# A change to a kernel

A Trainium2 kernel in raw Bass. Each change is traced through the code before it is run; then its result is given, and at the end why.

## The inputs

From the reference program:

~~~python
kernel_name = 'mk_xattn_ffn_d1_seqx_r8_363d4e'
~~~

The reference program's inputs, by name, type and shape:

~~~text
x: float32 [8, 128, 128]
ctx_1024: float32 [8, 128, 128]
L0_xattn_Wq: float32 [128, 128]
L0_xattn_bq: float32 [128]
L0_xattn_Wk: float32 [128, 128]
L0_xattn_bk: float32 [128]
L0_xattn_Wv: float32 [128, 128]
L0_xattn_bv: float32 [128]
L0_xattn_Wo: float32 [128, 128]
L0_xattn_bo: float32 [128]
L0_ffn_wq: float32 [128, 128]
L0_ffn_wk: float32 [128, 128]
L0_ffn_wv: float32 [128, 128]
L0_ffn_wo: float32 [128, 128]
L0_ffn_w1: float32 [128, 512]
L0_ffn_w2: float32 [512, 128]
L0_ffn_w3: float32 [128, 512]
L0_ffn_attn_norm_w: float32 [128]
L0_ffn_ff_norm_w: float32 [128]
L0_ffn_moe_norm_w: float32 [128]
L0_ffn_router_w: float32 [128, 8]
L0_ffn_ew1: float32 [8, 128, 128]
L0_ffn_ew2: float32 [8, 128, 128]
L0_ffn_ew3: float32 [8, 128, 128]
~~~

## The kernel

This version passes the check below. Parts that the changes do not touch are left out, as marked.

~~~python
from contextlib import ExitStack
import concourse.bass as bass
from concourse import mybir
F32 = mybir.dt.float32
F32R = mybir.dt.float32r
BF16 = mybir.dt.bfloat16
ALU = mybir.AluOpType
ACT = mybir.ActivationFunctionType
AX_X = mybir.AxisListType.X
P = 128
D = 128
H = 16
DK = D // H
FF = 512
NE = 8
EH = 128
EPS = 1e-5
SCALE = 1.0 / float(DK) ** 0.5
MASKED = -1e30
TERMS = 3
# ... lines 21 to 29 stand in the diff
ROWS = ("bv", "bo", "attn_w", "ff_w", "moe_w")
def build(nc, x, ctxT, proj_a, proj_b, row_vectors, gate, up_, down, out):
    B = x.shape[0]
    NI = 2 * B
    NP = B // 2
    NC = B // 4
    NJ = FF // P + NE
    ND = FF // P
    with ExitStack() as ctx:
# ... lines 39 to 44 left out
        x_sb = sb("x_sb", [P, B, D])
        xn = sb("xn", [P, B, D])
        x2 = sb("x2", [P, B, D])
        xn2 = sb("xn2", [P, B, D])
        hh = xn
        xh = sb("xh", [P, B, D])
# ... lines 51 to 54 left out
        hT = ctxT_sb[:, 0:4 * P].rearrange("p (a n) -> p a n", a=2)
# ... lines 56 to 59 left out
        q_parts = sb("q_parts", [P, 2, TERMS, 2 * P], BF16)
        k_parts = sb("k_parts", [P, 2, 2 * TERMS - 1, 2 * P], BF16)
        q_stack = sb("q_stack", [P, NP, H, 2 * P], BF16)
        k_stack = sb("k_stack", [P, NP, H, 2 * P], BF16)
        v_aug = sb("v_aug", [P, B, H, DK + 1])
# ... lines 65 to 83 left out
        ones_row = sb("ones_row", [2, 2 * P], BF16)
        ident = sb("ident", [P, P])
        ident_bf = sb("ident_bf", [P, P], BF16)
        causal_bf = sb("causal_bf", [P, P], BF16)
# ... lines 88 to 95 left out
        rows = {name: rows_sb[:, n, :] for n, name in enumerate(ROWS)}
        gate_w = sb("gate_w", [P, NJ * P])
        up_w = sb("up_w", [P, NJ * P])
# ... lines 99 to 102 left out
        down_w = sb("down_w", [P, NJ, D])
        logits = sb("logits", [P, B, NE])
        rt = sb("rt", [P, 6, 4, NE])
        rmx = sb("rmx", [P, 2, 4])
        cmp = sb("cmp", [P, 2, 4, NE, NE])
        before = sb("before", [P, NE, NE])
# ... lines 109 to 113 left out
        late = q_stack[:, 0, :, :].rearrange("p h n -> p (h n)").bitcast(F32)
# ... lines 115 to 119 left out
        o_ps = pb("o_ps", [P, 4 * P])
        oT_ps = pb("oT_ps", [P, 4 * P])
        m_ps = pb("m_ps", [P, 4 * P])
        f_ps = pb("f_ps", [P, 4 * P])
# ... lines 124 to 126 left out
        scratch = nc.dram_tensor("parts_dram", (2 * NP, 1 + TERMS, P, TERMS * 2 * P), BF16, kind="Internal").ap()
# ... lines 128 to 131 left out
        ld_rows = sem("ld_rows")
        ld_up = sem("ld_up")
        ld_down = sem("ld_down")
        consts = sem("consts")
        c_zero = sem("c_zero")
        row_set = sem("row_set")
        k_ones = sem("k_ones")
        ones_set = sem("ones_set")
# ... lines 140 to 143 left out
        ln1_ready = sem("ln1_ready")
        xbo_ready = sem("xbo_ready")
# ... lines 146 to 155 left out
        q_split = sem("q_split")
        k_split = sem("k_split")
        k_wrap = sem("k_wrap")
        q_out = sem("q_out")
        k_out = sem("k_out")
        stack = [sem(f"stack{f}") for f in range(2 * NP)]
        v_ps = sem("v_ps")
        v_ready = sem("v_ready")
# ... lines 164 to 169 left out
        maxrow_ready = sem("maxrow_ready")
        maxrow_in = [sem("maxrow_in0"), sem("maxrow_in1")]
        sk_ready = sem("sk_ready")
# ... lines 173 to 180 left out
        onT_sb = sem("onT_sb")
        wo_ready = sem("wo_ready")
        wo_read = sem("wo_read")
        st2 = sem("st2")
        ss_a = sem("ss_a")
        rr_a = sem("rr_a")
        awn_done = sem("awn_done")
        h_ready = sem("h_ready")
        hT_psr = sem("hT_psr")
        hT_sb = sem("hT_sb")
        hsplit = sem("hsplit")
        xh_ready = sem("xh_ready")
        wsplit = sem("wsplit")
        rt_shift = sem("rt_shift")
        rt_exp = sem("rt_exp")
# ... lines 196 to 211 left out
        stored = sem("stored")
# ... lines 213 to 216 left out
        def in_stack(b):
            return b // 2, slice(P * (b % 2), P * (b % 2 + 1))
        def front_of(slot):
            if slot in (1, 3):
                return 2 + slot // 2
            p, odd = divmod(slot - 2 - LAG_POST, 2)
            return NP + p if not odd and 0 <= p < NP else None
        def hfront_of(slot):
            p, odd = divmod(slot - B - GAP - 2 - LAG_POST, 2)
            return p if not odd and 0 <= p < NP else None
        def router_of(slot):
            for c in range(NC):
# ... lines 229 to 242 stand in the diff
            return m_ps if f < 2 else f_ps
        S = NI + GAP
        PE_EARLY = {(S + 1, 1): 0, (S + 2, 0): 1, (S + 2, 2): 2, (S + 3, 0): 3, (S + 3, 2): 4, (S + 4, 0): 5,
                    (S + 4, 2): 6}
        ACT_EARLY = {(S + 1, 3): 0, (S + 2, 1): 1, (S + 2, 3): 2, (S + 3, 1): 3, (S + 3, 3): 4, (S + 4, 1): 5,
                     (S + 4, 3): 6}
        DVE_EARLY = {(S + 2, 1): 0, (S + 2, 2): 1, (S + 3, 1): 2, (S + 3, 2): 3, (S + 4, 1): 4, (S + 4, 2): 5}
        def bank(q):
            return slice(4 * P * (q % 2), 4 * P * (q % 2 + 1))
        block = ctx.enter_context(nc.Block())
        @block.sync
        def _(sp):
            x_v = x.rearrange("b s d -> s b d")
            sp.dma_start(x_sb[:, 0:2, :], x_v[:, 0:2, :]).then_inc(ld_x[0], 16)
# ... lines 257 to 306 stand in the diff
                    b = 4 * c + 2 * t
                    sp.dma_start(out.rearrange("b s d -> s b d")[:, b:b + 2, :], y_out[:, b:b + 2, :])\
                        .then_inc(stored, 16)
            sp.wait_ge(stored, 16 * 2 * NC)
        @block.gpsimd
        def _(pool):
            chain = [0]
            def link(ins):
                chain[0] += 1
                ins.then_inc(pool_chain, 1)
                pool.wait_ge(pool_chain, chain[0])
# ... lines 318 to 320 left out
            pool.affine_select(out=ident[:, :], in_=ident[:, :], compare_op=ALU.not_equal, fill=1.0, base=0,
                               pattern=[[-1, P]], channel_multiplier=1).then_inc(consts, 1)
# ... lines 323 to 327 left out
            def split_k(f):
                pool.wait_ge(k_sb, f + 1)
                if f >= 2:
                    pool.wait_ge(k_out, 16 * (f - 1))
                s, r, t = qk[:, f % 2, 1], resid[:, 1], k_parts[:, f % 2]
                link(pool.tensor_tensor(r, s, t[:, 0], ALU.subtract))
                pool.tensor_scalar(t[:, 1], r, 1.0, 0.0, ALU.mult, ALU.add).then_inc(k_split, 1)
                pool.wait_ge(k_split, 2 * f + 1)
                pool.tensor_tensor(t[:, 2], r, t[:, 1], ALU.subtract).then_inc(k_split, 1)
            def split_x(f):
                pool.wait_ge(xnT_sb, f + 1)
                c, src = pair_cols(f - NP), inT[:, f % 2, :]
                link(pool.tensor_scalar(xn2T_hi[:, c], src, 1.0, 0.0, ALU.mult, ALU.add))
                pool.tensor_tensor(xn2T_lo[:, c], src, xn2T_hi[:, c].bitcast(F32), ALU.subtract)\
                    .then_inc(xsplit, 1)
            def split_h(p):
                pool.wait_ge(hT_sb, p + 1)
                c = pair_cols(p)
                link(pool.tensor_scalar(hT_hi[:, c], hT[:, p % 2], 1.0, 0.0, ALU.mult, ALU.add))
                pool.tensor_tensor(hT_lo[:, c], hT[:, p % 2], hT_hi[:, c].bitcast(F32), ALU.subtract)\
# ... lines 348 to 353 stand in the diff
                        .then_inc(wsplit, 1)
            def rstd2(b):
                pool.wait_ge(ln2_stats, b + 1)
                pool.tensor_tensor(rstd[:, 1, b:b + 1], ve[:, 1, b:b + 1], half_neg[:, b:b + 1], ALU.pow)\
                    .then_inc(ln2_rstd, 1)
            def rms(kind, t):
                link(pool.tensor_scalar(ms[:, kind, t], ss[:, kind, t], 1.0 / D, EPS, ALU.mult, ALU.add))
                return pool.tensor_tensor(rr[:, kind, t], ms[:, kind, t], half_neg[:, t], ALU.pow)
            def mask(i, q):
                pool.wait_ge(exp_done, NQ * i + q + 1)
# ... lines 364 to 420 stand in the diff
                for t in range(4):
                    pool.wait_ge(y1_mul, 4 * c + t + 1)
                    pool.tensor_tensor(y1[:, t, :], y1[:, t, :], xh[:, 4 * c + t, :], ALU.add)\
                        .then_inc(y1_ready, 1)
                for t in range(0, 4, 2):
                    pool.wait_ge(ss_m, 4 * c + t + 2)
                    rms(2, slice(4 * c + t, 4 * c + t + 2)).then_inc(rr_m, 1)
        @block.scalar
        def _(act):
            act.dma_start(pa[:, :], proj_a).then_inc(ld_pa, 16)
            act.dma_start(rows_sb[:, :, :].rearrange("p r d -> p (r d)"),
                          bass.AP(tensor=row_vectors.tensor, offset=row_vectors.offset,
                                  ap=[[0, P], [1, len(ROWS) * D]])).then_inc(ld_rows, 16)
            act.dma_start(pb_[:, :], proj_b).then_inc(ld_pb, 16)
            def evac_xnT(f):
                act.wait_ge(xnT_ps, f + 1)
                if f >= 2:
                    act.wait_ge(v_ps, f - 1)
                if f >= NP + 2:
                    act.wait_ge(xsplit, f - NP - 1)
                act.copy(inT[:, f % 2, :], f_ps[:, 0:2 * P]).then_inc(xnT_sb, 1)
# ... lines 442 to 447 left out
            def evac_k(f):
                act.wait_ge(k_ps if f < 2 else q_ps, f + 1)
                if f >= 2:
                    act.wait_ge(k_split, 2 * (f - 1))
                    act.wait_ge(k_wrap, f - 1)
                    act.wait_ge(k_out, 16 * (f - 1))
                evac_part(f, 1, front_k_ps(f), bk_sb, k_parts[:, f % 2, 0]).then_inc(k_sb, 1)
            def evac_q(f):
                act.wait_ge(q_ps, f + 1)
                if f >= 2:
                    act.wait_ge(q_split, f - 1)
                    act.wait_ge(q_out, 16 * (f - 1))
                evac_part(f, 0, f_ps[:, 0:2 * P], bq_sb, q_parts[:, f % 2, 0]).then_inc(q_sb, 1)
            def exps(i, q):
                act.wait_ge(sk_ready, NQ * i + q + 1)
                if i >= 2:
                    act.wait_ge(pv_done, NQ * (i - 1))
                act.activation(probs[:, i % 2, QH * P * q:QH * P * (q + 1)], s_kq[:, bank(q)], ACT.Exp,
                               scale=SCALE).then_inc(exp_done, 1)
            def take_maxrow(i):
                act.wait_ge(maxT_ready, i + 1)
                if i >= 2:
                    act.wait_ge(maxrow_in[i % 2], 16 * (i // 2))
                act.copy(maxrow[:, i % 2, :], m_ps[0:2 * H, 0:P]).then_inc(maxrow_ready, 1)
            def evac_o(i):
                act.wait_ge(pv_done, NQ * (i + 1))
                if i >= 2:
                    act.wait_ge(oT_ready, 2 * (i - 1))
                act.copy(o_sb[:, i % 2, :], o_ps[:, :]).then_inc(o_out, 1)
            def evac_onT(i):
                act.wait_ge(onT_ready, i + 1)
                if i >= 2:
                    act.wait_ge(wo_ready, i - 1)
                act.copy(o_normT[:, i % 2, :], m_ps[:, 0:P]).then_inc(onT_sb, 1)
            def attn_out(i):
# ... lines 483 to 485 left out
                    act.wait_ge(awn_done, b - 1)
                act.copy(aw[:, i % 2, :], m_ps[:, 0:P]).then_inc(wo_read, 1)
                act.wait_ge(wo_read, i + 1)
# ... lines 489 to 500 stand in the diff
                    act.wait_ge(g_ready, J - 1)
                act.activation(sil[:, J % 2, :], hu_ps[J % 2][:, 0:4 * P], ACT.Silu).then_inc(silu_done, 1)
            def square(kind, src, done, c, t):
                if 4 * c + t:
                    act.wait_ge(done, 4 * c + t)
                act.activation(junk[:, :], src[:, t, :], ACT.Square,
                               accum_out=ss[:, kind, 4 * c + t:4 * c + t + 1]).then_inc(done, 1)
            def moe_squares(c):
                act.wait_ge(ss_f, 4 * (c + 1))
                for t in range(4):
                    act.wait_ge(acc_step, 4 * (NE * (c + 1) - 1) + t + 1)
                    square(2, moe, ss_m, c, t)
            def ff_block(J):
                c, j = divmod(J, NJ)
# ... lines 515 to 517 left out
                if j == ND + 1:
                    act.wait_ge(dense_ready, c + 1)
                    if c:
                        act.wait_ge(y1_mul, 4 * c)
                    act.copy(f_sb[:, :, :].rearrange("p t d -> p (t d)"), d_ps[:, :]).then_inc(dense_sb, 1)
                    act.wait_ge(dense_sb, c + 1)
# ... lines 524 to 567 stand in the diff
        @block.tensor
        def _(pe):
            def need(sems, count):
                for s in sems:
                    pe.wait_ge(s, count)
            def front_in(f):
                if f == 1:
                    pe.wait_ge(q_sb, 1)
                if f >= 2:
                    pe.wait_ge(v_ready, f)
                src = xn if f < NP else xn2
                pe.wait_ge(ln1_ready if f < NP else ln2_ready, 2 * (f % NP) + 2)
# ... lines 580 to 582 left out
            def front_k(f):
# ... lines 584 to 591 left out
                w, src = (wts["wkT"], ctxT_sb[:, pair_cols(f)]) if f < NP else (wts["fwk"], inT[:, f % 2, :])
                pe.matmul(front_k_ps(f), w[:, :], src, start=True, stop=True).then_inc(k_ps, 1)
            def front_q(f):
                pe.wait_ge(xnT_sb, f + 1)
                w = wts["wqT"] if f < NP else wts["fwq"]
                pe.matmul(f_ps[:, 0:2 * P], w[:, :], inT[:, f % 2, :], start=True, stop=True).then_inc(q_ps, 1)
            def front_v(f):
# ... lines 599 to 605 left out
                for t in range(2):
                    src = ctxT_sb[:, cols(2 * f + t)] if f < NP else inT[:, f % 2, cols(t)]
# ... lines 608 to 613 left out
            def scores_for_max(i, q):
                u = NQ * i + q
                if q == 0 and i % 2 == 0:
                    pe.wait_ge(stack[i // 2], 16 * 2 * TERMS)
# ... lines 618 to 622 left out
                if causal:
                    pe.matmul(o, ident_bf[:, :],
                              causal_bf[:, :].rearrange("p (a k) -> p a k", a=1).broadcast_to([P, QH, P]),
                              start=True, stop=False, skip_group_check=True)
                for n in range(QH):
                    h = QH * q + n
# ... lines 629 to 642 stand in the diff
                u = NQ * i + q
                if u == 0:
                    pe.wait_ge(k_ones, 16)
# ... lines 646 to 651 left out
                for n in range(QH):
                    h = QH * q + n
                    mm = pe.matmul(o[:, cols(n)], k_stack[0:SROWS + 2, p, h, c], q_stack[0:SROWS + 2, p, h, c],
                                   start=True, stop=True)
                mm.then_inc(sk_ready, 1)
            def probs_v(i, q):
                b, u = i % B, NQ * i + q
                if u == 0:
                    pe.wait_ge(ones_set, 2)
                if q == 0:
                    pe.wait_ge(v_ready, i // 2 + 1)
                if q == 0 and i >= 1:
                    pe.wait_ge(o_out, i)
                if i >= B:
                    pe.wait_ge(masked, u - NQ * B + 1)
                else:
                    pe.wait_ge(exp_done, u + 1)
                for n in range(QH):
                    h = QH * q + n
                    mm = pe.matmul(o_ps[32 * n:32 * n + DK + 1, cols(q)], v_aug[:, b, h, :],
                                   probs[:, i % 2, cols(h)], start=True, stop=True)
                mm.then_inc(pv_done, 1)
            def o_transpose(i, half):
                pe.wait_ge(o_out, i + 1)
                if i == 0:
                    pe.wait_ge(k_sb, 2)
                if i >= 1:
                    pe.wait_ge(on_ready, i)
# ... lines 680 to 694 stand in the diff
                pe.wait_ge(v_ready, 2 * NP)
                if p >= 1:
                    pe.wait_ge(hT_sb, p)
                pe.wait_ge(h_ready, 2 * p + 2)
                for t in range(2):
                    mm = pe.transpose(f_ps[:, cols(t)], hh[:, 2 * p + t, :], ident[:, :])
                mm.then_inc(hT_psr, 1)
            pe.wait_ge(consts, 1)
            front_in(0)
            front_k(0)
            front_q(0)
# ... lines 706 to 710 left out
            pe.wait_ge(consts, 3)
# ... lines 712 to 741 left out
            def down_expert(c, e):
                k = NE * c + e
                pe.wait_ge(g_ready, NJ * c + ND + e + 1)
                if k < 2:
                    pe.wait_ge((on_ready, wo_read)[k], NI)
                else:
                    pe.wait_ge(acc_step, 4 * (k - 1))
                for t in range(4):
                    mm = pe.matmul(e_ps[k % 2][:, cols(t)], g_exp[:, k % 2, cols(t)], down_w[:, ND + e, :],
                                   start=True, stop=True)
                mm.then_inc(down_ready, 1)
            def ff_block(J):
                c, j = divmod(J, NJ)
                up(J)
                if c and j == 0:
                    down_expert(c - 1, NE - 1)
                if j == ND:
                    down_dense(c)
# ... lines 760 to 795 stand in the diff
        @block.vector
        def _(dve):
            chain = [0]
            def link(ins):
                chain[0] += 1
                ins.then_inc(dve_chain, 1)
                dve.wait_ge(dve_chain, chain[0])
            def ln1_stats(p):
                dve.wait_ge(ld_x[min(p, 1)], 16)
                for b in (2 * p, 2 * p + 1):
                    link(dve.bn_stats(stats[:, 0, b, :], x_sb[:, b, :]))
                    dve.bn_aggr(mv[:, 0, b, :], stats[:, 0, b, :]).then_inc(ln_stats, 1)
            def ln1_apply(p):
                dve.wait_ge(ln_rstd, p + 1)
                for b in (2 * p, 2 * p + 1):
                    dve.tensor_scalar(xn[:, b, :], x_sb[:, b, :], mv[:, 0, b, 0:1], rstd[:, 0, b:b + 1],
                                      ALU.subtract, ALU.mult).then_inc(ln1_ready, 1)
            def split_q(f, step):
# ... lines 814 to 827 left out
            def wrap_k(f):
                dve.wait_ge(k_split, 2 * f + 1)
                if f >= 2:
                    dve.wait_ge(k_out, 16 * (f - 1))
                dve.tensor_copy(k_parts[:, f % 2, TERMS:], k_parts[:, f % 2, 0:TERMS - 1]).then_inc(k_wrap, 1)
            def take_v(f):
                dve.wait_ge(v_ps, f + 1)
                b = 2 * (f % NP)
                src = front_v_ps(f)[:, 0:2 * P].rearrange("p (b h d) -> p b h d", b=2, h=H)
                dst = v_aug[:, b:b + 2, :, 0:DK]
                if f < NP:
                    if f == 0:
                        dve.wait_ge(ld_rows, 16)
                    for t in range(2):
                        ins = dve.tensor_tensor(dst[:, t], src[:, t],
# ... lines 843 to 848 left out
            def maxima(i, q):
                dve.wait_ge(sq_ready, NQ * i + q + 1)
                dve.tensor_reduce(negmax[:, i % 2, QH * q:QH * (q + 1)],
                                  s_qk[:, bank(q)].rearrange("p (h k) -> p h k", h=QH), AX_X, ALU.max,
                                  negate=True).then_inc(max_done, 1)
            def split_max(i, part):
# ... lines 855 to 863 left out
            def reciprocal(i):
# ... lines 865 to 867 left out
            def normalise(i):
# ... lines 869 to 875 left out
            def residual(b):
                dve.wait_ge(wo_ready, b + 1)
                dve.wait_ge(xbo_ready, b + 1)
                dve.tensor_tensor(x2[:, b, :], m_ps[:, 0:P], x_sb[:, b, :], ALU.add).then_inc(wo_read, 1)
            def ln2_stats_step(b, step):
                if step == 0:
                    dve.wait_ge(wo_read, b + 1)
                    dve.bn_stats(stats[:, 1, b, :], x2[:, b, :]).then_inc(st2, 1)
                if step == 1:
                    dve.wait_ge(st2, 2 * b + 1)
                    dve.bn_aggr(mv[:, 1, b, :], stats[:, 1, b, :]).then_inc(st2, 1)
                if step == 2:
                    dve.wait_ge(st2, 2 * b + 2)
                    dve.tensor_scalar(ve[:, 1, b:b + 1], mv[:, 1, b, 1:2], EPS, None, ALU.add)\
                        .then_inc(ln2_stats, 1)
            def ln2_apply(b):
# ... lines 892 to 898 stand in the diff
                    .then_inc(awn_done, 1)
                dve.wait_ge(awn_done, b + 1)
                dve.tensor_tensor(hh[:, b, :], awn[:, b % 2, :], xn2[:, b, :], ALU.add).then_inc(h_ready, 1)
            def route_shift(c):
                lg = logits[:, 4 * c:4 * c + 4, :]
                dve.wait_ge(v_ready, NP + 2 * c + 2)
                if c:
                    dve.wait_ge(rt_shift, c)
                link(dve.tensor_reduce(rmx[:, 0, :], lg, AX_X, ALU.max))
                dve.tensor_tensor(rt[:, 2 + c], lg, wide(rmx[:, 0, :]), ALU.subtract).then_inc(rt_shift, 1)
            def wide(v):
                return v.rearrange("p (t a) -> p t a", a=1).broadcast_to([P, 4, NE])
            def route_gates(c):
                dve.wait_ge(rt_exp, c + 1)
                if c:
                    dve.wait_ge(gates_ready, c)
                dve.wait_ge(consts, 4)
# ... lines 916 to 930 left out
            def gated(J):
                c, j = divmod(J, NJ)
                dve.wait_ge(silu_done, J + 1)
                if j < ND:
# ... lines 935 to 938 left out
                    dst = g_dense[:, j, :]
                else:
# ... lines 941 to 945 left out
                    dst = g_exp[:, k % 2, :]
                dve.tensor_tensor(dst, sil[:, J % 2, :], hu_ps[J % 2][:, 4 * P:8 * P], ALU.mult)\
                    .then_inc(g_ready, 1)
            def add_expert(c, e):
# ... lines 950 to 955 left out
                for t in range(4):
                    g = gates[:, 4 * c + t, e:e + 1]
                    src = e_ps[k % 2][:, cols(t)]
# ... lines 959 to 977 left out
            def ff_block(J):
# ... lines 979 to 986 left out
                if j == ND + 4:
                    if c == 0:
                        dve.wait_ge(xh_ready, B)
                    dve.wait_ge(rr_f, c + 1)
                    if c:
                        dve.wait_ge(y_ready, 4 * c)
                    for t in range(4):
                        dve.scalar_tensor_tensor(out=y1[:, t, :], in0=f_sb[:, t, :],
# ... lines 995 to 1013 stand in the diff
            ln1_stats(3)
# ... lines 1015 to 1061 stand in the diff
            finish(NC - 1)
def kernel(**inputs):
    import numpy as _np
    import concourse.bacc as _bacc
# ... lines 1066 to 1069 left out
    xa = {n: a["L0_xattn_" + n] for n in ("Wq", "bq", "Wk", "bk", "Wv", "bv", "Wo", "bo")}
# ... lines 1071 to 1087 left out
    args = [nc.dram_tensor(name, v.shape, _mybir.dt.from_np(v.dtype), kind="ExternalInput").ap()
# ... lines 1089 to 1093 left out
~~~

## The check

Each version is built for the chip and then run in the instruction-level simulator with its race detector on. The run must end, and the outputs must be finite and agree with the reference within bounds. A version can fail by a data race, a semaphore race, a deadlock, NaN or inf, wrong values, a read of memory that it has not written, or a refusal by the build. The simulator fills memory that was never written with NaN and refuses most reads of bytes that still belong to an earlier tile.

## Change 1, to the kernel above

~~~diff
--- before.py
+++ after.py
@@ -21,9 +21,7 @@
 SROWS = TERMS * TERMS * DK
 QH = 4
 NQ = H // QH
-FRONT_IN, FRONT_QK, FRONT_V = 2, 3, 0
-LAG_EXP, LAG_POST = 2, 4
-LAG_PV = 4 * LAG_EXP + 2
+LAG_POST = 4
 GAP = 1
 PROJ_A = ("wqT", "wkT", "bq", "bk")
 PROJ_B = ("wvT", "woT", "fwq", "fwk", "fwv", "fwo", "router")
@@ -229,14 +227,29 @@
                 if slot == 2 + LAG_POST + 4 * c + 3:
                     return c
             return None
-        SLOTS = NI + GAP + LAG_POST + 1
+        SLOTS = NI + GAP + LAG_POST + 2
         def item_at(slot):
             if 0 <= slot < B:
                 return slot
             return slot - GAP if B + GAP <= slot < NI + GAP else None
-        def quarter_at(unit):
-            i = item_at(unit // NQ)
-            return None if i is None else (i, unit % NQ)
+        def cross_at(slot, odd=None):
+            i = item_at(slot)
+            return i if i is not None and i < B and odd in (None, i % 2) else None
+        def self_at(slot):
+            i = item_at(slot)
+            return i if i is not None and i >= B else None
+        def self_front_of(slot):
+            f = front_of(slot)
+            return f if f is not None and f >= NP else None
+        def at(stage, which, *args):
+            if which is not None:
+                stage(which, *args)
+        def early(table, slot, place):
+            return table.get((slot - NI - GAP, place))
+        PE_EARLY = {(1, 1): 0, (2, 0): 1, (2, 2): 2, (3, 0): 3, (3, 2): 4, (4, 0): 5, (4, 2): 6}
+        ACT_EARLY = {(1, 1): 0, (2, 0): 1, (2, 1): 2, (3, 0): 3, (3, 1): 4, (4, 0): 5, (4, 1): 6}
+        DVE_EARLY = {(2, 0): 0, (2, 1): 1, (3, 0): 2, (3, 1): 3, (4, 0): 4, (4, 1): 5}
+        WEIGHTS = {(2, 0): 0, (2, 1): 1, (2, 2): 2, (4, 0): 3, (4, 1): 4, (4, 2): 5, (5, 0): 6, (5, 1): 7, (5, 2): 8, (7, 0): 9, (7, 1): 10, (7, 2): 11}
         def front_k_ps(f):
             return oT_ps[:, 0:2 * P] if f < 2 else f_ps[:, 2 * P:4 * P]
         def front_v_ps(f):
@@ -257,50 +270,64 @@
             sp.dma_start(ctxT_sb[:, 0:4 * P], ctxT[:, 0:4 * P]).then_inc(ld_ctx[0], 16)
             sp.dma_start(x_sb[:, 2:B, :], x_v[:, 2:B, :]).then_inc(ld_x[1], 16)
             sp.dma_start(ctxT_sb[:, 4 * P:], ctxT[:, 4 * P:]).then_inc(ld_ctx[1], 16)
-            def store_parts(f):
-                q, k = q_parts[:, f % 2], k_parts[:, f % 2]
+            def store_q(f):
+                sp.wait_ge(q_split, f + 1)
+                sp.dma_start(scratch[f, 0], q_parts[:, f % 2].rearrange("p t n -> p (t n)")).then_inc(q_out, 16)
+            def store_k(f):
+                k = k_parts[:, f % 2]
                 rotations = bass.AP(tensor=k.tensor, offset=k.offset,
                                     ap=[list(k.ap[0]), [2 * P, TERMS], [1, TERMS * 2 * P]])
-                sp.wait_ge(q_split, f + 1)
-                sp.dma_start(scratch[f, 0], q.rearrange("p t n -> p (t n)")).then_inc(q_out, 16)
                 sp.wait_ge(k_split, 2 * (f + 1))
                 sp.wait_ge(k_wrap, f + 1)
                 sp.dma_start(scratch[f, 1:].rearrange("s p m -> p s m"), rotations).then_inc(k_out, 16)
-            def load_stack(f):
-                p = f % NP
+            def load_rows(f, s, dst, src):
+                r = slice(s * TERMS * DK, (s + 1) * TERMS * DK)
+                sp.dma_start(dst[r, f % NP, :, :], src.rearrange("(h d) (t n) -> (d t) h n", h=H, t=TERMS))\
+                    .then_inc(stack[f], 16)
+            def load_q(f):
                 if f >= NP:
                     sp.wait_ge(sk_ready, NQ * (2 * (f - NP) + 2))
-                for stored, dst, src in ((q_out, q_stack, [0] * TERMS), (k_out, k_stack, range(1, 1 + TERMS))):
-                    sp.wait_ge(stored, 16 * (f + 1))
-                    for s in range(TERMS):
-                        r = slice(s * TERMS * DK, (s + 1) * TERMS * DK)
-                        sp.dma_start(dst[r, p, :, :],
-                                     scratch[f, src[s]].rearrange("(h d) (t n) -> (d t) h n", h=H, t=TERMS))\
-                            .then_inc(stack[f], 16)
+                sp.wait_ge(q_out, 16 * (f + 1))
+                for s in range(TERMS):
+                    load_rows(f, s, q_stack, scratch[f, 0])
+            def load_k(f):
+                if f >= NP:
+                    sp.wait_ge(sk_ready, NQ * (2 * (f - NP) + 2))
+                sp.wait_ge(k_out, 16 * (f + 1))
+                for s in range(TERMS):
+                    load_rows(f, s, k_stack, scratch[f, 1 + s])
+            def load_weights(n):
+                dst, src, done = ((gate_w[:, :], gate, ld_up), (up_w[:, :], up_, ld_up),
+                                  (down_w[:, :, :].rearrange("p j d -> p (j d)"), down, ld_down))[n]
+                sp.dma_start(dst, src).then_inc(done, 16)
+            def set_ones(_):
+                sp.wait_ge(row_set, 1)
+                sp.dma_start(k_stack[SROWS:SROWS + 2, :, :, :].rearrange("r p h n -> r (p h) n"),
+                             ones_row[:, :].rearrange("r (a n) -> r a n", a=1).broadcast_to([2, NP * H, 2 * P]))\
+                    .then_inc(k_ones, 16)
             def maxrows(i):
                 sp.wait_ge(maxrow_ready, i + 1)
                 p, c = in_stack(i % B)
                 sp.dma_start(q_stack[SROWS:SROWS + 2, p, :, c], maxrow[:, i % 2, :])\
                     .then_inc(maxrow_in[i % 2], 16)
-            store_parts(0)
-            load_stack(0)
-            sp.wait_ge(row_set, 1)
-            sp.dma_start(k_stack[SROWS:SROWS + 2, :, :, :].rearrange("r p h n -> r (p h) n"),
-                         ones_row[:, :].rearrange("r (a n) -> r a n", a=1).broadcast_to([2, NP * H, 2 * P]))\
-                .then_inc(k_ones, 16)
-            store_parts(1)
-            load_stack(1)
+            store_q(0)
+            store_k(0)
+            load_q(0)
+            load_k(0)
+            set_ones(0)
+            store_q(1)
+            store_k(1)
+            load_q(1)
+            load_k(1)
             for n in range(SLOTS):
-                if item_at(n - 1) is not None:
-                    maxrows(item_at(n - 1))
-                if n == 1:
-                    sp.dma_start(gate_w[:, :], gate).then_inc(ld_up, 16)
-                    sp.dma_start(up_w[:, :], up_).then_inc(ld_up, 16)
-                if n == 3:
-                    sp.dma_start(down_w[:, :, :].rearrange("p j d -> p (j d)"), down).then_inc(ld_down, 16)
-                if front_of(n - 1) is not None:
-                    store_parts(front_of(n - 1))
-                    load_stack(front_of(n - 1))
+                at(maxrows, item_at(n - 1))
+                at(load_weights, {1: 0}.get(n))
+                at(load_weights, {1: 1}.get(n))
+                at(load_weights, {3: 2}.get(n))
+                at(store_q, front_of(n - 1))
+                at(store_k, front_of(n - 1))
+                at(load_q, front_of(n - 1))
+                at(load_k, front_of(n - 1))
             for c in range(NC):
                 for t in range(2):
                     sp.wait_ge(y_ready, 4 * c + 2 * t + 2)
@@ -348,6 +375,8 @@
                     .then_inc(hsplit, 1)
             def split_weights(j):
                 c = cols(j)
+                if j == 0:
+                    pool.wait_ge(ld_up, 32)
                 for w, hi, lo in ((gate_w, gate_hi, gate_lo), (up_w, up_hi, up_lo)):
                     link(pool.tensor_scalar(hi[:, c], w[:, c], 1.0, 0.0, ALU.mult, ALU.add))
                     pool.tensor_tensor(lo[:, c], w[:, c], hi[:, c].bitcast(F32), ALU.subtract)\
@@ -364,57 +393,54 @@
                 v = probs[:, i % 2, QH * P * q:QH * P * (q + 1)].rearrange("p (h q) -> p h q", h=QH)
                 pool.affine_select(out=v, in_=v, compare_op=ALU.is_ge, fill=0.0, base=0,
                                    pattern=[[0, QH], [1, P]], channel_multiplier=-1).then_inc(masked, 1)
+            def more_constants(_):
+                link(pool.memset(ident_bf[:, :], 0.0))
+                pool.affine_select(out=ident_bf[:, :], in_=ident_bf[:, :], compare_op=ALU.not_equal, fill=1.0,
+                                   base=0, pattern=[[-1, P]], channel_multiplier=1).then_inc(consts, 1)
+                link(pool.memset(causal_bf[:, :], 0.0))
+                pool.affine_select(out=causal_bf[:, :], in_=causal_bf[:, :], compare_op=ALU.is_ge, fill=MASKED,
+                                   base=0, pattern=[[-1, P]], channel_multiplier=1).then_inc(consts, 1)
+                link(pool.memset(before[:, :, :], 1.0))
+                pool.affine_select(out=before[:, :, :], in_=before[:, :, :], compare_op=ALU.is_gt, fill=0.0,
+                                   base=0, pattern=[[1, NE], [-1, NE]], channel_multiplier=0).then_inc(consts, 1)
+            def add_bo(p):
+                if p == 0:
+                    pool.wait_ge(ld_rows, 16)
+                pool.wait_ge(ln1_ready, 2 * p + 2)
+                for b in (2 * p, 2 * p + 1):
+                    pool.tensor_tensor(x_sb[:, b, :], x_sb[:, b, :], rows["bo"][:, :], ALU.add)\
+                        .then_inc(xbo_ready, 1)
+            def rstd_a(i):
+                pool.wait_ge(ss_a, i - B + 1)
+                rms(0, slice(i - B, i - B + 1)).then_inc(rr_a, 1)
+            def add_x2(i):
+                pool.wait_ge(h_ready, i - B + 1)
+                pool.tensor_tensor(xh[:, i - B, :], x2[:, i - B, :], hh[:, i - B, :], ALU.add).then_inc(xh_ready, 1)
             rstd1(0)
             split_k(0)
             rstd1(1)
             split_k(1)
-            link(pool.memset(ident_bf[:, :], 0.0))
-            pool.affine_select(out=ident_bf[:, :], in_=ident_bf[:, :], compare_op=ALU.not_equal, fill=1.0,
-                               base=0, pattern=[[-1, P]], channel_multiplier=1).then_inc(consts, 1)
-            link(pool.memset(causal_bf[:, :], 0.0))
-            pool.affine_select(out=causal_bf[:, :], in_=causal_bf[:, :], compare_op=ALU.is_ge, fill=MASKED,
-                               base=0, pattern=[[-1, P]], channel_multiplier=1).then_inc(consts, 1)
-            link(pool.memset(before[:, :, :], 1.0))
-            pool.affine_select(out=before[:, :, :], in_=before[:, :, :], compare_op=ALU.is_gt, fill=0.0,
-                               base=0, pattern=[[1, NE], [-1, NE]], channel_multiplier=0).then_inc(consts, 1)
+            more_constants(0)
             rstd1(2)
             rstd1(3)
-            pool.wait_ge(ld_rows, 16)
-            for p in range(NP):
-                pool.wait_ge(ln1_ready, 2 * p + 2)
-                for b in (2 * p, 2 * p + 1):
-                    pool.tensor_tensor(x_sb[:, b, :], x_sb[:, b, :], rows["bo"][:, :], ALU.add)\
-                        .then_inc(xbo_ready, 1)
-            weights_left = list(range(NJ))
+            add_bo(0)
+            add_bo(1)
+            add_bo(2)
+            add_bo(3)
             for n in range(SLOTS):
-                f, i, j = front_of(n), item_at(n - LAG_EXP), item_at(n - LAG_POST)
-                late = item_at(n - LAG_POST - 1)
-                own_mask = i is not None and i >= B
-                if own_mask:
-                    for q in range(NQ):
-                        mask(i, q)
-                if f is not None:
-                    split_k(f)
-                if j is not None and j < B:
-                    rstd2(j)
-                if j is not None and j >= B:
-                    pool.wait_ge(ss_a, j - B + 1)
-                    rms(0, slice(j - B, j - B + 1)).then_inc(rr_a, 1)
-                if f is not None and f >= NP:
-                    split_x(f)
-                if n == 2:
-                    pool.wait_ge(ld_up, 32)
-                if n >= 2 and f is None:
-                    for _ in range(3):
-                        if weights_left:
-                            split_weights(weights_left.pop(0))
-                if late is not None and late >= B:
-                    b = late - B
-                    pool.wait_ge(h_ready, b + 1)
-                    pool.tensor_tensor(xh[:, b, :], x2[:, b, :], hh[:, b, :], ALU.add).then_inc(xh_ready, 1)
-                p = hfront_of(n)
-                if p is not None:
-                    split_h(p)
+                at(mask, self_at(n - 2), 0)
+                at(mask, self_at(n - 2), 1)
+                at(mask, self_at(n - 2), 2)
+                at(split_k, front_of(n))
+                at(mask, self_at(n - 2), 3)
+                at(rstd2, cross_at(n - 4))
+                at(rstd_a, self_at(n - 4))
+                at(split_x, self_front_of(n))
+                at(split_weights, WEIGHTS.get((n, 0)))
+                at(split_weights, WEIGHTS.get((n, 1)))
+                at(split_weights, WEIGHTS.get((n, 2)))
+                at(add_x2, self_at(n - 5))
+                at(split_h, hfront_of(n))
             for c in range(NC):
                 pool.wait_ge(ss_f, 4 * (c + 1))
                 rms(1, slice(4 * c, 4 * c + 4)).then_inc(rr_f, 1)
@@ -489,12 +515,15 @@
                 act.activation(junk[:, :], aw[:, i % 2, :], ACT.Square, accum_out=ss[:, 0, b:b + 1])\
                     .then_inc(ss_a, 1)
                 act.wait_ge(ss_a, b + 1)
-            evac_xnT(0)
-            evac_k(0)
-            evac_q(0)
-            evac_k(1)
-            evac_xnT(1)
-            evac_q(1)
+            def evac_hT(p):
+                act.wait_ge(hT_psr, p + 1)
+                if p >= 2:
+                    act.wait_ge(hsplit, p - 1)
+                act.copy(hT[:, p % 2, :], f_ps[:, 0:2 * P]).then_inc(hT_sb, 1)
+            def route_exp(c):
+                act.wait_ge(rt_shift, c + 1)
+                act.activation(rt[:, 4 + c].rearrange("p t e -> p (t e)"),
+                               rt[:, 2 + c].rearrange("p t e -> p (t e)"), ACT.Exp).then_inc(rt_exp, 1)
             def silu(J):
                 act.wait_ge(up_ready, J + 1)
                 if J >= 2:
@@ -524,44 +553,28 @@
                     act.wait_ge(*((ss_m, 4 * c) if c else (ss_a, B)))
                     for t in range(4):
                         square(1, f_sb, ss_f, c, t)
+            evac_xnT(0)
+            evac_k(0)
+            evac_q(0)
+            evac_k(1)
+            evac_xnT(1)
+            evac_q(1)
             for n in range(SLOTS):
-                f, i, j = front_of(n), item_at(n - LAG_EXP), item_at(n - LAG_POST)
-                pv, p = item_at(n - LAG_EXP - 1), hfront_of(n)
-                if i is not None:
-                    exps(i, 0)
-                if pv is not None:
-                    evac_o(pv)
-                if item_at(n - 1) is not None:
-                    take_maxrow(item_at(n - 1))
-                if i is not None:
-                    exps(i, 1)
-                if (n, 1) in ACT_EARLY:
-                    ff_block(ACT_EARLY[n, 1])
-                if j is not None:
-                    evac_onT(j)
-                if i is not None:
-                    exps(i, 2)
-                if f is not None:
-                    evac_xnT(f)
-                if j is not None and j >= B:
-                    attn_out(j)
-                if i is not None:
-                    exps(i, 3)
-                if f is not None:
-                    evac_k(f)
-                    evac_q(f)
-                if p is not None:
-                    act.wait_ge(hT_psr, p + 1)
-                    if p >= 2:
-                        act.wait_ge(hsplit, p - 1)
-                    act.copy(hT[:, p % 2, :], f_ps[:, 0:2 * P]).then_inc(hT_sb, 1)
-                c = router_of(n)
-                if c is not None:
-                    act.wait_ge(rt_shift, c + 1)
-                    act.activation(rt[:, 4 + c].rearrange("p t e -> p (t e)"),
-                                   rt[:, 2 + c].rearrange("p t e -> p (t e)"), ACT.Exp).then_inc(rt_exp, 1)
-                if (n, 3) in ACT_EARLY:
-                    ff_block(ACT_EARLY[n, 3])
+                at(exps, item_at(n - 2), 0)
+                at(take_maxrow, item_at(n - 1))
+                at(evac_xnT, front_of(n))
+                at(evac_o, item_at(n - 3))
+                at(exps, item_at(n - 2), 1)
+                at(ff_block, early(ACT_EARLY, n, 0))
+                at(evac_onT, item_at(n - 4))
+                at(evac_k, front_of(n))
+                at(evac_q, front_of(n))
+                at(exps, item_at(n - 2), 2)
+                at(attn_out, self_at(n - 4))
+                at(exps, item_at(n - 2), 3)
+                at(evac_hT, hfront_of(n))
+                at(route_exp, router_of(n))
+                at(ff_block, early(ACT_EARLY, n, 1))
             for J in range(len(ACT_EARLY), NC * NJ):
                 ff_block(J)
             moe_squares(NC - 1)
@@ -629,14 +642,11 @@
                     mm = pe.matmul(o[:, n], q_stack[0:SROWS, p, h, c], k_stack[0:SROWS, p, h, c],
                                    start=not causal, stop=True, skip_group_check=causal)
                 mm.then_inc(sq_ready, 1)
-            def max_transpose(n, i):
+            m_read = [(v_ready, 2)]
+            def max_transpose(i):
                 pe.wait_ge(neg_split, i + 1)
-                if i == 0:
-                    pe.wait_ge(v_ready, 2)
-                if i >= 1:
-                    pe.wait_ge(maxrow_ready, i)
-                if item_at(n - 1 - LAG_POST) is not None:
-                    pe.wait_ge(wo_read, item_at(n - 1 - LAG_POST) + 1)
+                pe.wait_ge(*m_read.pop())
+                m_read.append((maxrow_ready, i + 1))
                 pe.matmul(m_ps[0:2 * H, 0:P], neg_parts[:, i % 2].rearrange("p t h -> p (t h)"), ident_bf[:, :],
                           start=True, stop=True).then_inc(maxT_ready, 1)
             def scores_for_exp(i, q):
@@ -680,15 +690,17 @@
                 for g in (2 * half, 2 * half + 1):
                     mm = pe.transpose(oT_ps[:, cols(g)], o_sb[:, i % 2, cols(g)], ident[:, :])
                 mm.then_inc(oT_ready, 1)
-            def on_transpose(n, i):
+            def on_transpose(i):
                 pe.wait_ge(on_ready, i + 1)
-                if item_at(n - 1) is not None:
-                    pe.wait_ge(maxrow_ready, item_at(n - 1) + 1)
-                if i >= 1:
-                    pe.wait_ge(wo_read, i)
+                pe.wait_ge(*m_read.pop())
+                m_read.append((onT_sb, i + 1))
                 pe.transpose(m_ps[:, 0:P], o_norm[:, i % 2, :], ident[:, :]).then_inc(onT_ready, 1)
             def project_o(i):
                 pe.wait_ge(onT_sb, i + 1)
+                if m_read[-1][0] is not onT_sb:
+                    pe.wait_ge(*m_read[-1])
+                m_read.pop()
+                m_read.append((wo_read, i + 1))
                 pe.matmul(m_ps[:, 0:P], o_normT[:, i % 2, :], (wts["woT"] if i < B else wts["fwo"])[:, :],
                           start=True, stop=True).then_inc(wo_ready, 1)
             def h_transpose(p):
@@ -760,36 +772,31 @@
                 if j > ND:
                     down_expert(c, j - ND - 1)
             for n in range(SLOTS):
-                f, j, ot = front_of(n), item_at(n - LAG_POST), item_at(n - LAG_EXP - 1)
-                for q in range(NQ):
-                    sq, sk, pv = (quarter_at(NQ * n + q - lag) for lag in (0, NQ * LAG_EXP, LAG_PV))
-                    if pv is not None and pv[1] == NQ - 1:
-                        probs_v(*pv)
-                    if sq is not None:
-                        scores_for_max(*sq)
-                    if q == 1 and item_at(n - 1) is not None:
-                        max_transpose(n, item_at(n - 1))
-                    if q == 2 and j is not None:
-                        on_transpose(n, j)
-                    if q == 3 and j is not None:
-                        project_o(j)
-                    if sk is not None:
-                        scores_for_exp(*sk)
-                    if pv is not None and pv[1] != NQ - 1:
-                        probs_v(*pv)
-                    if q == FRONT_V and front_of(n - 1) is not None:
-                        front_v(front_of(n - 1))
-                    if q == FRONT_IN and f is not None:
-                        front_in(f)
-                    if q == FRONT_QK and f is not None:
-                        front_k(f)
-                        front_q(f)
-                    if q >= 2 and ot is not None:
-                        o_transpose(ot, q - 2)
-                    if q == 2 and hfront_of(n) is not None:
-                        h_transpose(hfront_of(n))
-                    if (n, q) in PE_EARLY:
-                        ff_block(PE_EARLY[n, q])
+                at(scores_for_max, item_at(n), 0)
+                at(scores_for_exp, item_at(n - 2), 0)
+                at(probs_v, item_at(n - 3), 2)
+                at(max_transpose, item_at(n - 1))
+                at(front_in, front_of(n))
+                at(ff_block, early(PE_EARLY, n, 0))
+                at(probs_v, item_at(n - 3), 3)
+                at(scores_for_max, item_at(n), 1)
+                at(scores_for_exp, item_at(n - 2), 1)
+                at(front_k, front_of(n))
+                at(front_q, front_of(n))
+                at(on_transpose, item_at(n - 4))
+                at(ff_block, early(PE_EARLY, n, 1))
+                at(scores_for_max, item_at(n), 2)
+                at(scores_for_exp, item_at(n - 2), 2)
+                at(probs_v, item_at(n - 2), 0)
+                at(o_transpose, item_at(n - 3), 0)
+                at(project_o, item_at(n - 4))
+                at(h_transpose, hfront_of(n))
+                at(ff_block, early(PE_EARLY, n, 2))
+                at(scores_for_max, item_at(n), 3)
+                at(scores_for_exp, item_at(n - 2), 3)
+                at(probs_v, item_at(n - 2), 1)
+                at(o_transpose, item_at(n - 3), 1)
+                at(front_v, front_of(n))
             for J in range(len(PE_EARLY), NC * NJ):
                 ff_block(J)
             down_expert(NC - 1, NE - 1)
@@ -892,7 +899,8 @@
                 dve.wait_ge(ln2_rstd, b + 1)
                 dve.tensor_scalar(xn2[:, b, :], x2[:, b, :], mv[:, 1, b, 0:1], rstd[:, 1, b:b + 1],
                                   ALU.subtract, ALU.mult).then_inc(ln2_ready, 1)
-            def attn_norm(b):
+            def attn_norm(i):
+                b = i - B
                 dve.wait_ge(rr_a, b + 1)
                 dve.scalar_tensor_tensor(out=awn[:, b % 2, :], in0=aw[:, b % 2, :], scalar=rr[:, 0, b:b + 1],
                                          in1=rows["attn_w"][:, :], op0=ALU.mult, op1=ALU.mult)\
@@ -995,19 +1003,27 @@
                                                  scalar=rr[:, 1, 4 * c + t:4 * c + t + 1],
                                                  in1=rows["ff_w"][:, :], op0=ALU.mult, op1=ALU.mult)\
                             .then_inc(y1_mul, 1)
+            def set_ones_row(_):
+                dve.memset(ones_row[:, :], 1.0).then_inc(row_set, 1)
+            def set_ones_columns(_):
+                dve.memset(v_aug[:, :, :, DK:DK + 1], 1.0).then_inc(ones_set, 1)
+            def clear_o(_):
+                dve.memset(o_ps[:, :], 0.0).then_inc(ones_set, 1)
             ln1_stats(0)
-            dve.memset(ones_row[:, :], 1.0).then_inc(row_set, 1)
+            set_ones_row(0)
             ln1_apply(0)
-            dve.memset(v_aug[:, :, :, DK:DK + 1], 1.0).then_inc(ones_set, 1)
+            set_ones_columns(0)
             ln1_stats(1)
-            for step in range(3):
-                split_q(0, step)
+            split_q(0, 0)
+            split_q(0, 1)
+            split_q(0, 2)
             wrap_k(0)
             ln1_apply(1)
             take_v(0)
-            dve.memset(o_ps[:, :], 0.0).then_inc(ones_set, 1)
-            for step in range(3):
-                split_q(1, step)
+            clear_o(0)
+            split_q(1, 0)
+            split_q(1, 1)
+            split_q(1, 2)
             wrap_k(1)
             take_v(1)
             ln1_stats(2)
@@ -1015,47 +1031,30 @@
             ln1_apply(2)
             ln1_apply(3)
             for n in range(SLOTS):
-                i, f, j, last = item_at(n), front_of(n), item_at(n - LAG_POST), item_at(n - LAG_POST - 1)
-                coming = item_at(n + 1 - LAG_POST)
-                front = front_of(n - 1)
-                if i is not None:
-                    maxima(i, 0)
-                if front is not None:
-                    split_q(front, 1)
-                if last is not None and last < B and last % 2 == 0:
-                    ln2_apply(last)
-                if last is not None and last >= B:
-                    attn_norm(last - B)
-                if front is not None:
-                    split_q(front, 2)
-                for q in (1, 2):
-                    if i is not None:
-                        maxima(i, q)
-                    if (n, q) in DVE_EARLY:
-                        ff_block(DVE_EARLY[n, q])
-                    if q == 1 and front is not None:
-                        take_v(front)
-                cross = j is not None and j < B
-                if i is not None:
-                    maxima(i, 3)
-                if cross:
-                    residual(j)
-                for step in range(3):
-                    if cross:
-                        ln2_stats_step(j, step)
-                    if i is not None and step < 2:
-                        split_max(i, step)
-                    if coming is not None and step:
-                        (reciprocal, normalise)[step - 1](coming)
-                if f is not None:
-                    wrap_k(f)
-                    split_q(f, 0)
-                if cross and j % 2:
-                    ln2_apply(j)
-                if router_of(n) is not None:
-                    route_shift(router_of(n))
-                if 0 <= n - NI - GAP < NC:
-                    route_gates(n - NI - GAP)
+                at(maxima, item_at(n), 0)
+                at(split_q, front_of(n - 1), 1)
+                at(ln2_apply, cross_at(n - 5, 0))
+                at(attn_norm, self_at(n - 5))
+                at(split_q, front_of(n - 1), 2)
+                at(maxima, item_at(n), 1)
+                at(ff_block, early(DVE_EARLY, n, 0))
+                at(take_v, front_of(n - 1))
+                at(maxima, item_at(n), 2)
+                at(ff_block, early(DVE_EARLY, n, 1))
+                at(residual, cross_at(n - 4))
+                at(maxima, item_at(n), 3)
+                at(ln2_stats_step, cross_at(n - 4), 0)
+                at(split_max, item_at(n), 0)
+                at(ln2_stats_step, cross_at(n - 4), 1)
+                at(split_max, item_at(n), 1)
+                at(reciprocal, item_at(n - 3))
+                at(ln2_stats_step, cross_at(n - 4), 2)
+                at(normalise, item_at(n - 3))
+                at(wrap_k, front_of(n))
+                at(split_q, front_of(n), 0)
+                at(ln2_apply, cross_at(n - 4, 1))
+                at(route_shift, router_of(n))
+                at(route_gates, {NI + GAP: 0, NI + GAP + 1: 1}.get(n))
             for J in range(len(DVE_EARLY), NC * NJ):
                 ff_block(J)
             add_expert(NC - 1, NE - 1)
~~~

### Trace

1. Hunks in the diff's order.
 - Constants: four lag names and `LAG_PV` go; `LAG_POST = 4` stays.
 - Helpers: `SLOTS` gains one; `quarter_at` goes; `cross_at`, `self_at`, `self_front_of`, `at` and `early` come, with `PE_EARLY`, `ACT_EARLY`, `DVE_EARLY` keyed by relative slots, and `WEIGHTS`.
 - sync: `store_parts` and `load_stack` are split into q and k halves.
 - gpsimd: the `ld_up` wait moves into `split_weights(0)`; constants, `add_bo`, `rstd_a`, `add_x2` become functions; the slot loop is flattened, with `split_k` ahead of the fourth mask.
 - scalar: `evac_hT` and `route_exp` become functions; the slot loop is reordered.
 - tensor: `m_read` replaces explicit waits on bank `m_ps`; the loop is flattened, and `front_v` moves to the end of its own slot.
 - vector: `attn_norm` takes `i`; memsets become functions; the loop is flattened, with `residual` ahead of `maxima(n, 3)`.

2. Sizes. `add_bo(0)` to `add_bo(3)` replace `range(NP)`, so NP = 4, B = 8, NI = 16, NC = 2. NJ = 512/128 + 8 = 12 and ND = 4. `SLOTS = NI + GAP + LAG_POST + 2` = 23, so slots run 0 to 22. Slot 22 has no item work: `item_at(17)` is None, and so are the later ones; 22 − 15 = 7 is odd for `hfront_of`. The extra slot is empty.

3. Does `m_read` lose a wait on `m_ps`? At slot 1 `max_transpose(0)` pops `(v_ready, 2)` and leaves `(maxrow_ready, 1)`. At slot 4 `max_transpose(3)` waits for maxrow 3; `on_transpose(0)` pops `(maxrow_ready, 4)` and leaves `(onT_sb, 1)`; `project_o(0)` waits `onT_sb` 1 and leaves `(wo_read, 1)`. Slot 5's `max_transpose(4)` waits for that. In slot 9 no max transpose exists and `on_transpose(5)` pops `(wo_read, 5)`, left by `project_o(4)` in slot 8. Every PE write waits for the last reader of the bank. This closes.

4. Does `front_v` at the end of its slot meet a stale `f_ps`? Fronts sit in slots 1, 3, 6, 8, 10, 12, never adjacent. `take_v(front_of(n - 1))` follows on VectorE one slot later, and the next `front_in(f)` has `pe.wait_ge(v_ready, f)`. The waits inside `front_v` lie in the left-out lines 599 to 605; the function itself is unaltered and no PE wait separated `front_q` from it in the old order that is now removed on printed lines.

5. Do the moved waits cycle? With `residual(n - 4)` before `maxima(n, 3)`, PE reaches `project_o(n - 4)` before `scores_for_max(n, 3)`; it needs `evac_onT(n - 4)`, which ScalarE runs after `exps(n - 2, 1)`, already fed by PE. `split_k` before `mask(…, 3)` needs `evac_k`, which ScalarE runs before `exps(…, 2)`. No cycle in these.

6. Gpsimd weights: `WEIGHTS` names slots 2, 4, 5, 7 with three each, 12 in all, the slots without a front that the old `weights_left` used. `ld_up` 32 is awaited at j = 0. `add_x2` and `rstd_a` receive item numbers and subtract B. Closed.

7. Early feed-forward blocks. The new tables, such as `PE_EARLY = {(1, 1): 0, (2, 0): 1, ...`, stand before `def front_k_ps`. Is anything else bound to those names? The hunk ends at context line `def front_v_ps(f):`. The unaltered kernel continues after it with `return m_ps if f < 2 else f_ps`, `S = NI + GAP`, and `PE_EARLY = {(S + 1, 1): 0, (S + 2, 0): 1, ...`, likewise `ACT_EARLY` and `DVE_EARLY`. No minus line removes them. The line counts agree: the first hunk shrinks by 2, the second grows by 15, and the next header moves 257 to 270, exactly +13. The old assignments therefore survive and run later in the same function, before the engine blocks are built.

8. Which keys does `early` then search? It returns `table.get((slot - NI - GAP, place))`, so the first component is slot − 17, from −17 to 5. The surviving keys begin with S + 1 = 18 up to S + 4 = 21. For n = 18 the lookup is (1, 0), (1, 1), (1, 2): none present. For n = 19 it is (2, …), for n = 21 it is (4, …), for n = 22 it is (5, …): none present. Every `at(ff_block, early(...))` receives None and emits nothing, on all three engines.

9. What starts after the slots? The tail loops remain: PE and ScalarE run `range(len(PE_EARLY), NC * NJ)` and `range(len(ACT_EARLY), …)`, both tables of length 7, so J = 7 to 23. VectorE runs from `len(DVE_EARLY)` = 6. Blocks 0 to 6 are never issued on PE or ScalarE, and 0 to 5 never on VectorE.

10. Semaphores at that point. `g_ready` is incremented in `gated`, `silu_done` in `silu`; with no early block both stand at 0. VectorE's first is `ff_block(6)`; its `gated(6)` does `dve.wait_ge(silu_done, J + 1)`, so 7. ScalarE's first is `silu(7)`: `act.wait_ge(up_ready, J + 1)` = 8 and, as J ≥ 2, `act.wait_ge(g_ready, J - 1)` = 6. Part of each `ff_block` is left out, but on printed lines `silu(7)` cannot issue until six `gated` complete, and the first `gated` cannot issue until seven silus complete.

11. Could other increments meet these counts? On the printed lines `silu_done` comes only from the `ACT.Silu` activation and `g_ready` only from the gating multiply. Both waits stay at 0 for ever. On PE, `up(7)` has its waits in left-out lines, but whatever it does cannot raise either count. The sync engine then waits for `y_ready`, and no output store occurs. The Trainium skill's hang page lists an unsatisfiable set of semaphore waits as a kernel-level cause of hangs.

12. Weighing: the slot reordering closes where traced. The overwritten tables are certain on every schedule and leave ScalarE and VectorE each waiting for the other right after the slots. No wrong value can be stored first, since the stores depend on those blocks. The forecast is a hang.

Verdict before the run: it deadlocks (chance of passing: 3 in 100).

### Result

The version deadlocked.

~~~text
DeadlockException: Deadlock detected!
simulate(): machine quiescent with 29 timeline(s) still parked — deadlock:
  core 0 I-1081: parked on SemWait { wait: SyncWait { sync_type: semaphore, id: 179, ant_name: Some("up_ready"), wait_mode: sem_ge_imm, wait_value: Some(8), wait_reg: None }, receive_overhead_ns: 4 }
  core 0 I-206: parked on SemWait { wait: SyncWait { sync_type: semaphore, id: 193, ant_name: Some("y_ready"), wait_mode: sem_ge_imm, wait_value: Some(2), wait_reg: None }, receive_overhead_ns: 0 }
  core 0 I-2591: parked on SemWait { wait: SyncWait { sync_type: semaphore, id: 181, ant_name: Some("g_ready"), wait_mode: sem_ge_imm, wait_value: Some(6), wait_reg: None }, receive_overhead_ns: 29 }
  core 0 I-3417: parked on SemWait { wait: SyncWait { sync_type: semaphore, id: 180, ant_name: Some("silu_done"), wait_mode: sem_ge_imm, wait_value: Some(7), wait_reg: None }, receive_overhead_ns: 11 }
  core 0 I-552: parked on SemWait { wait: SyncWait { sync_type: semaphore, id: 186, ant_name: Some("ss_f"), wait_mode: sem_ge_imm, wait_value: Some(4), wait_reg: None }, receive_overhead_ns: 35 }
[cut]
~~~

## Trying a fix

Steps 7 to 10 found it: the surviving `S`-keyed tables hide the relative ones. ScalarE parks at `up_ready` 8, VectorE at `silu_done` 7; `g_ready` 6 is likely `up(7)` on PE. The message is cut. Deleting the three old tables lets `early` find its keys.

~~~diff
--- before.py
+++ after.py
@@ -256,9 +256,4 @@
             return m_ps if f < 2 else f_ps
         S = NI + GAP
-        PE_EARLY = {(S + 1, 1): 0, (S + 2, 0): 1, (S + 2, 2): 2, (S + 3, 0): 3, (S + 3, 2): 4, (S + 4, 0): 5,
-                    (S + 4, 2): 6}
-        ACT_EARLY = {(S + 1, 3): 0, (S + 2, 1): 1, (S + 2, 3): 2, (S + 3, 1): 3, (S + 3, 3): 4, (S + 4, 1): 5,
-                     (S + 4, 3): 6}
-        DVE_EARLY = {(S + 2, 1): 0, (S + 2, 2): 1, (S + 3, 1): 2, (S + 3, 2): 3, (S + 4, 1): 4, (S + 4, 2): 5}
         def bank(q):
             return slice(4 * P * (q % 2), 4 * P * (q % 2 + 1))
~~~

With `slot - 17` as key, blocks 0 to 6 run in slots 18 to 21, and `up(4)`, `silu(4)` and `gated(4)` each follow work issued earlier. `down_expert(0, 0)` needs `g_ready` 5, which VectorE gives after `attn_norm(15)`, independent of PE's later work. The new risk is a PSUM reuse between these blocks and the reordered last slots, which the hang hid; the left-out waits in `up` and `down_dense` are unseen. A pass is expected. Chance of passing: 85 in 100.

The patched version passed the check.

The run confirms that the deletion cures the fault: the deadlock is gone and the outputs agree within the check's bounds, though the patched version was not run on a chip. It adds no wait and gives up no part of the change. The sentence "blocks 0 to 6 run in slots 18 to 21" holds for TensorE and ScalarE; VectorE runs only blocks 0 to 5 there, in slots 19 to 21, and block 6 in its tail loop. The PSUM reuse named as a risk showed no fault on this input; the waits left out of `up` and `down_dense` remain unread. `S = NI + GAP` stays behind, unused on the printed lines.

## Why change 1 failed

The engine functions are nested in `build` and read the binding that each table's name holds when they run, so the later of its two assignments decides. Before the change the keys were absolute and the loops asked `(n, q) in PE_EARLY`, so table and lookup agreed. On a chip the same counts would never be reached, and the Trainium skill's page on hangs names unsatisfiable semaphore waits as a cause; not run.

The trace in hindsight. The forecast was right, and steps 7 to 10 decided it. Step 12's "ScalarE and VectorE each waiting for the other" is false as the first stop: ScalarE is parked earlier, on `up_ready`, and the ring passes through TensorE, likely in `up(7)`. Step 4's "no PE wait separated `front_q` from it in the old order that is now removed" is false: for a front in slot n the old loop issued `probs_v` for the item of slot n - 2, quarter 2, with its `exp_done` or `masked` wait, before `front_v`, and the new loop issues it after. Step 4 also rested on left-out lines of `front_v`. Step 1's "four lag names" is false in a small point: beside `LAG_PV` the removed names are `FRONT_IN`, `FRONT_QK` and `FRONT_V`, which are quarter places, and one lag, `LAG_EXP`. The patched version keeps the new order and passed, which supports the conclusions of steps 3 to 6, for the simulator only.

To carry over. When a change adds or moves the definition of a name, look in the unchanged lines for a later assignment to that name in the same scope. Where loops skip by a table's length, check that the skipped blocks were really issued.
